# A change to a kernel

A Trainium2 kernel in Tile. Each change is traced through the code before it is run; then its result is given, and at the end why.

## The inputs

From the reference program:

~~~python
kernel_name = 'mk_xattn_ffn_d2_seqx_r4_0f458c'
~~~

The reference program's inputs, by name, type and shape:

~~~text
x: float32 [16, 512, 256]
ctx_1024: float32 [16, 1601, 256]
mask_BxS2_if1: int32 [16, 1601]
L0_xattn_q_w: float32 [256, 256]
L0_xattn_q_b: float32 [256]
L0_xattn_k_w: float32 [256, 256]
L0_xattn_k_b: float32 [256]
L0_xattn_v_w: float32 [256, 256]
L0_xattn_v_b: float32 [256]
L0_xattn_o_w: float32 [256, 256]
L0_xattn_o_b: float32 [256]
L0_ffn_wf: float32 [256, 256]
L0_ffn_uf: float32 [256, 256]
L0_ffn_bf: float32 [256]
L0_ffn_wi: float32 [256, 256]
L0_ffn_ui: float32 [256, 256]
L0_ffn_bi: float32 [256]
L0_ffn_wc: float32 [256, 256]
L0_ffn_uc: float32 [256, 256]
L0_ffn_bc: float32 [256]
L0_ffn_wo: float32 [256, 256]
L0_ffn_uo: float32 [256, 256]
L0_ffn_bo: float32 [256]
L0_ffn_in_c: float32 [256]
L1_xattn_W_q: float32 [256, 256]
L1_xattn_b_q: float32 [256]
L1_xattn_W_k: float32 [256, 256]
L1_xattn_b_k: float32 [256]
L1_xattn_W_v: float32 [256, 256]
L1_xattn_b_v: float32 [256]
L1_xattn_W_o: float32 [256, 256]
L1_xattn_b_o: float32 [256]
L1_ffn_Wg: float32 [8, 256]
L1_ffn_W1: float32 [8, 256, 1024]
L1_ffn_b1: float32 [8, 1024]
L1_ffn_W2: float32 [8, 1024, 256]
L1_ffn_b2: float32 [8, 256]
~~~

## The kernel

This version passes the check below. Parts that the changes do not touch are left out, as marked.

~~~python
import math
from contextlib import ExitStack
from types import SimpleNamespace
import numpy as np
import concourse.bass as bass
import concourse.tile as tile
from concourse import mybir
from concourse._compat import with_exitstack
from concourse.ap import dram_disjoint_views
F32 = mybir.dt.float32
F32R = mybir.dt.float32r
I32 = mybir.dt.int32
AF = mybir.ActivationFunctionType
ALU = mybir.AluOpType
AX = mybir.AxisListType
PSUM = bass.MemoryType.PSUM
DRAM = bass.MemoryType.DRAM
P = 128
D = 256
DS = D + 2
NOWHERE = 1 << 20
H = 16
HD = 16
NG = 4
S = 512
NQ = S // P
SK = 1601
SKP = 1604
NPT = 10
WIN = 64
BW = P + WIN
E = 8
HID = 1024
NEG = -1.0e30
EPS = 1e-5
BQ0, BK0, BV0, BQ1, BK1, BV1, BG, CIN, KROW, QROW, B1 = 0, 4, 8, 10, 12, 14, 16, 22, 24, 25, 26
NCOL = B1 + E * (HID // P)
RO0, RO1, RFO, RB2 = 0, 256, 512, 768
NROW = RB2 + E * D
C_ID, C_UT, C_IOTA = 0, 128, 256
NCST = C_IOTA + E
C_COS, C_SIN, C_BAND, C_CAP = 0, 512, 1024, 1216
NCST0 = C_CAP + BW
def _capacity(tokens):
    return int(round(2 * tokens * 1.05 / E))
@with_exitstack
def tile_kernel(ctx: ExitStack, tc: tile.TileContext, a, out):
    nc = tc.nc
    B = out.shape[0]
    T = B * S
    CAP = _capacity(T)
    NTE = -(-CAP // P)
    CAPP = NTE * P
    const = ctx.enter_context(tc.tile_pool(name="const", bufs=1))
    dram = ctx.enter_context(tc.tile_pool(name="dram", bufs=1, space=DRAM))
    cst = const.tile([P, NCST], F32)
# ... lines 57 to 60 left out
    cols = const.tile([P, NCOL], F32)
    nc.sync.dma_start(out=cols, in_=a["cols"])
    rows = const.tile([1, RB2], F32)
    nc.sync.dma_start(out=rows, in_=a["rows"][:, 0:RB2])
    ones = const.tile([P, P], F32)
    nc.vector.memset(ones, 1.0)
    mhalf = const.tile([P, NQ], F32)
    nc.vector.memset(mhalf, -0.5)
    one_row = ones[0:1, :]
    bg_half = const.tile([P, 4], F32)
    nc.vector.tensor_scalar_mul(bg_half, cols[:, BG : BG + 4], 0.5)
    cu = const.tile([P, NQ, D], F32)
    qscale = const.tile([P, B], F32)
    slots = dram.tile([E * CAPP, DS], F32)
    x1_d = [dram.tile([P, NQ, D], F32, name=f"x1_d{b}") for b in range(B)]
    xnT_d = [dram.tile([P, 2, S], F32, name=f"xnT_d{b}") for b in range(B)]
    x3_d = [dram.tile([P, NQ, D], F32, name=f"x3_d{b}") for b in range(B)]
    def layernorm_stats(pool, x_t, mo, qs):
        for q in qs:
            st = pool.tile([P, 6], F32, name="st")
            nc.vector.bn_stats(st, x_t[:, q, :])
            nc.vector.bn_aggr(mo[:, q, :], st)
    def normalize(pool, o, x_t, mo, engine=nc.gpsimd):
        nc.vector.tensor_scalar_add(mo[:, :, 1], mo[:, :, 1], EPS)
        rs = pool.tile([P, NQ], F32, name="rs")
        nc.gpsimd.tensor_tensor(rs, mo[:, :, 1], mhalf, ALU.pow)
        for q in range(NQ):
            engine.tensor_scalar(
                o[:, q, :], x_t[:, q, :], mo[:, q, 0:1], rs[:, q : q + 1], ALU.subtract, ALU.mult
            )
    def fold_bias(pool, ps, bo, b_v, w_o, b_o):
        bvb = pool.tile([P, 2, P], F32, name="bvb", bufs=1)
# ... lines 93 to 99 left out
        nc.tensor.matmul(
            ps[:, 0:D], lhsT=one_row, rhs=rows[:, b_o : b_o + D], start=False, stop=True
        )
        nc.vector.tensor_copy(bo, ps[:, 0:D])
    ks_d = [dram.tile([H // 2, P, SKP], F32, name=f"ks_d{i}") for i in range(2)]
    kd_d = [dram.tile([H // 2, P, SKP], F32, name=f"kd_d{i}") for i in range(2)]
    qs_d = [dram.tile([H // 2, P, S], F32, name=f"qs_d{i}") for i in range(2)]
    m_d = dram.tile([B, SKP], F32, name="m_d")
    kept = const.tile([P, 2, -(-SK // P), B // 2], F32)
    rcnt = const.tile([P, B], F32)
    first_weights = [const.tile([P, 2, D], F32, name=f"{n}_w") for n in ("wk1", "wfo", "wq1")]
    wk1, wfo, wq1 = first_weights
    parts = ((0, 402), (402, 402), (804, 400), (1204, 400))
    def stacked(t_d, m, r):
        return t_d[4 * m : 4 * m + 4].rearrange("p (h r d) n -> (p h) r d n", h=2, r=4)[:, r]
    def key_pieces(pool, bank, bufs, pieces=2):
        st = {}
        KN = SKP // pieces
        def split(x, name, n):
            hi = pool.tile([P, n], F32, name=f"{name}hi", bufs=bufs.get(name, 2))
            lo = pool.tile([P, n], F32, name=f"{name}lo", bufs=bufs.get(name, 2))
            nc.vector.tensor_single_scalar(
                hi.bitcast(I32), x.bitcast(I32), -4096, op=ALU.bitwise_and
            )
            nc.gpsimd.tensor_sub(lo, x, hi)
            return hi, lo
        def mask_rows(b):
            st[b, "keep"] = pool.tile([P, SKP], F32, name="keep", bufs=1)
            nc.sync.dma_start(out=st[b, "keep"], in_=m_d[b : b + 1, :].to_broadcast([P, SKP]))
        def load(b, m, i):
            c0, n = parts[i]
            ck = pool.tile([P, 2, bufs.get("ck", S)], F32, name="ck" if "ck" in bufs else "ctxT", bufs=1 if "ck" in bufs else 2)
            nc.sync.dma_start(out=ck[:, :, 0:n], in_=a["ctxT"][b, :, :, c0 : c0 + n])
            st[b, m, i] = ck
        def project(b, m, i):
            c0, n = parts[i]
            ck = st.pop((b, m, i))
            if i == 0:
                st[b, m, "k"] = pool.tile([P, P + SKP], F32, name="kc", bufs=bufs.get("kc", 2))
                nc.gpsimd.memset(st[b, m, "k"][:, 0:P], 0.0)
                st[b, m, "sum"] = pool.tile([P, 4], F32, name="ksum")
# ... lines 141 to 159 left out
        def mean(b, m):
            t = pool.tile([P, 1], F32, name="kmean")
            nc.vector.tensor_reduce(t, st.pop((b, m, "sum")), AX.X, ALU.add, negate=True)
            nc.vector.tensor_mul(t, t, rcnt[:, b : b + 1])
            st[b, m, "mean"] = t
        def part_of(h, o=0):
            return slice(o + h * KN, o + (h + 1) * KN)
        def fill(b, m, h):
            u = pool.tile([P, KN], F32, name="u", bufs=1)
            nc.gpsimd.tensor_scalar(
                u, st[b, "keep"][:, part_of(h)], 1.0, st[b, m, "mean"], ALU.subtract, ALU.mult
            )
            st[b, m, "u"] = u
        def add(b, m, h):
            k = st[b, m, "k"][:, part_of(h, P)]
            nc.vector.scalar_tensor_tensor(
                k, k, cols[:, BK1 + m : BK1 + m + 1], st.pop((b, m, "u")), ALU.add, ALU.add
            )
        def halve(b, m, h):
            st[b, m, h, "halves"] = split(st[b, m, "k"][:, part_of(h, P)], "k", KN)
        def store(b, m, h):
            hi, lo = st.pop((b, m, h, "halves"))
            for r, t in ((0, hi), (2, hi), (1, lo), (3, lo)):
                nc.sync.dma_start(out=stacked(ks_d[b % 2], m, r)[:, :, part_of(h)], in_=t)
        def differ(b, m, h):
            k = st[b, m, "k"]
            u = pool.tile([P, KN], F32, name="u", bufs=1)
            nc.gpsimd.tensor_sub(u, k[:, part_of(h, P)], k[:, part_of(h)])
            st[b, m, "u"] = u
        def halve_d(b, m, h):
            st[b, m, h, "halves"] = split(st.pop((b, m, "u")), "k", KN)
        def store_d(b, m, h):
            hi, lo = st.pop((b, m, h, "halves"))
            for r, t in ((0, hi), (2, hi), (1, lo), (3, lo)):
                nc.sync.dma_start(out=stacked(kd_d[b % 2], m, r)[:, :, part_of(h)], in_=t)
        return SimpleNamespace(
# ... lines 196 to 208 left out
    with ExitStack() as l0:
        wp = l0.enter_context(tc.tile_pool(name="w0", bufs=1))
        pool = l0.enter_context(tc.tile_pool(name="l0", bufs=2))
        psum = l0.enter_context(tc.tile_pool(name="ps0", bufs=1, space=PSUM))
        l0.enter_context(tc.manual_schedule())
        def bank():
            return psum.tile([P, S], F32, name="x", tag="x", bufs=2)
        def weight(name, shape):
            t = wp.tile(shape, F32, name=name)
            nc.sync.dma_start(out=t, in_=a[name])
            return t
        state = {}
        def load_x(b):
            x_t = pool.tile([P, NQ, D], F32, name="x_t")
            nc.sync.dma_start(out=x_t, in_=a["x"][b])
            state[b]["x"] = x_t
        def load(b):
            ctxT = pool.tile([P, 2, S], F32, name="ctxT")
            nc.sync.dma_start(out=ctxT, in_=a["ctxT"][b, :, :, 0:S])
            state[b] = {"ctx": ctxT}
            load_x(b)
# ... lines 230 to 238 left out
        bq_s = wp.tile([P, 4], F32)
        nc.vector.tensor_scalar_mul(bq_s, cols[:, BQ0 : BQ0 + 4], HD**-0.5)
        zero = pool.tile([P, S], F32, name="rot")
        nc.gpsimd.memset(zero, 0.0)
        fill = pool.tile([P, S], F32, name="r")
        nc.vector.tensor_copy(fill, cols[:, QROW : QROW + 1].to_broadcast([P, S]))
        k_d = [dram.tile([NG, P, S], F32, name=f"k_d{i}") for i in range(2)]
        q_d = [dram.tile([NG, P, S], F32, name=f"q_d{i}") for i in range(2)]
        raw_d = [dram.tile([NG, P, S], F32, name=f"raw_d{i}") for i in range(2)]
        rec_d = [dram.tile([H, S], F32, name=f"rec0_d{i}") for i in range(2)]
        nm_d = [dram.tile([HD, P], F32, name=f"nm0_d{i}") for i in range(NG)]
# ... lines 250 to 254 left out
        def load_first_weights():
            for w, name in zip(first_weights, ("wk1", "wfo", "wq1")):
                nc.sync.dma_start(out=w, in_=a[name])
        gates = weight("gates", [P, 6, 2, D])
        uo = weight("uo", [P, 2, D])
        b_out = wp.tile([P, D], F32)
# ... lines 261 to 263 left out
        bo = wp.tile([P, D], F32)
        flat = slots.rearrange("(p r) d -> p (r d)", p=P)
        empty = wp.tile([P, 2, DS], F32)
        nc.gpsimd.memset(empty, 0.0)
        nc.gpsimd.memset(empty[:, :, D + 1 : DS].bitcast(I32), NOWHERE)
        def clear(c):
            nc.sync.dma_start(
                out=flat[:, 2 * c * DS : 2 * (c + 1) * DS],
                in_=empty.rearrange("p r d -> p (r d)"),
            )
        NCH = -(-SK // P)
        n4 = 4 * B
        mask = {}
        def load_masks():
            n = n4
            mask_i = wp.tile([n, SKP // 4], I32)
# ... lines 280 to 282 left out
            by_chunk = wp.tile([nb * NCH, 2, P], I32)
# ... lines 284 to 295 left out
        def count_masks():
            n, mask_i = n4, mask["i"]
            keep = wp.tile([n, SKP // 4], F32)
# ... lines 299 to 301 left out
            count = wp.tile([n, 1], F32)
            nc.vector.tensor_reduce(count, keep, AX.X, ALU.add)
            own = wp.tile([n, B], F32)
            nc.vector.tensor_reduce(
                own, ident[0:n, 0:n].rearrange("p (b r) -> p b r", r=4), AX.X, ALU.add
            )
            dg = wp.tile([n, B], F32)
            nc.vector.tensor_scalar_mul(dg, own, count)
            mask["dg"] = dg
        def apply_masks():
            n, dg = n4, mask["dg"]
            ps = bank()
            nc.tensor.matmul(ps[:, 0:B], lhsT=ones[0:n, :], rhs=dg, start=True, stop=True)
            nc.vector.tensor_scalar(qscale, ps[:, 0:B], 1.0, HD**-0.5, ALU.min, ALU.mult)
            nc.vector.tensor_single_scalar(rcnt, ps[:, 0:B], 1.0, op=ALU.max)
            nc.vector.reciprocal(rcnt, rcnt)
            nb = B // 2
            none = wp.tile([P, B], F32)
            nc.vector.tensor_scalar(none, qscale, -(HD**0.5), 1.0, ALU.mult, ALU.add)
            kc = wp.tile([nb * NCH, 2, P], F32)
# ... lines 322 to 324 left out
            for i in range(2):
                t = tp[:, i * P : i * P + nb * NCH]
                nc.tensor.transpose(t, kc[:, i, :], ident[0 : nb * NCH, 0 : nb * NCH])
                nc.vector.tensor_tensor(
                    kept[:, i],
                    t.rearrange("p (c b) -> p c b", b=nb),
                    none[:, None, i * nb : (i + 1) * nb].to_broadcast([P, NCH, nb]),
                    ALU.max,
                )
        vts = [[wp.tile([P, 2, H, 32], F32, name=f"v0_{i}{c}") for c in range(2)] for i in range(2)]
# ... lines 335 to 338 left out
        def at(when, fn, *args):
            jobs.append((when, len(jobs), fn, args))
        def stats(b, p):
            if p == 0:
                state[b]["mo"] = pool.tile([P, NQ, 2], F32, name="mo")
            layernorm_stats(pool, state[b]["x"], state[b]["mo"], (2 * p, 2 * p + 1))
        def norm(b, engine=nc.gpsimd):
            x_n = pool.tile([P, NQ, D], F32, name="x_n", bufs=2)
            normalize(pool, x_n, state[b]["x"], state[b].pop("mo"), engine)
            state[b]["x_n"] = x_n
        def add_bias(b):
            x_t = state[b]["x"]
            nc.gpsimd.tensor_add(x_t, x_t, bo[:, None, :].to_broadcast([P, NQ, D]))
        def turn(key, b, k):
            if k == 0:
                state[b][key] = pool.tile([P, 2, S], F32, name=key, bufs=1)
            tp = bank()
            for q in range(NQ):
                nc.tensor.transpose(
                    tp[:, q * P : (q + 1) * P], state[b]["x_n"][:, q, k * P : (k + 1) * P], ident
                )
            nc.scalar.copy(state[b][key][:, k, :], tp)
        def project(b, what, m):
# ... lines 362 to 375 left out
            r = pool.tile([P, S], F32, name="r")
            nc.scalar.activation(r, ps, AF.Identity, bias=bias, scale=mult)
            rot = pool.tile([P, S], F32, name="rot")
# ... lines 379 to 387 left out
        def rope(b, what, m):
            r, rot = state[b].pop(("r", what, m))
            engine = nc.gpsimd if b else nc.vector
            engine.tensor_mul(r, r, cos)
            engine.tensor_mul(rot, rot, sin)
            engine.tensor_add(r, r, rot)
            t_d = (k_d if what == "k" else q_d)[b % 2]
            rows_d = t_d[2 * m : 2 * m + 2].rearrange("g (j s) n -> (g j) s n", s=32)
            for i in range(2):
                nc.sync.dma_start(
                    out=rows_d[:, 8 * i : 8 * i + 8, :], in_=r[64 * i : 64 * i + 64, :]
                )
        def slot(b, g):
            for what, t_d in (("k", k_d), ("q", q_d)):
                t = pool.tile([P, S], F32, name=f"{what}T", bufs=4)
                nc.sync.dma_start(out=t, in_=t_d[b % 2][g])
                state[b][what, g] = t
# ... lines 405 to 421 left out
        def head_tile():
            return psum.tile([P, 2, 256], F32, name="s", tag="s", bufs=5)
        def maxima(b, g, half):
            qT, kT = state[b]["q", g], state[b]["k", g]
            if half == 0:
                state[b]["nm", g] = pool.tile([P, HD], F32, name="nm")
            nm = state[b]["nm", g]
            sc = [head_tile() for j in range(4)]
            for i in range(2):
                q = 2 * half + i
                lo = WIN if q == 0 else 0
                for j in range(4):
                    r0 = 32 * j
                    nc.tensor.matmul(
                        sc[j][:, i, lo:BW],
                        lhsT=qT[r0 : r0 + 32, q * P : (q + 1) * P],
                        rhs=kT[r0 : r0 + 32, q * P - WIN + lo : (q + 1) * P],
                        start=True,
                        stop=True,
                    )
            for i in range(2):
                q = 2 * half + i
                lo = WIN if q == 0 else 0
                for j in range(4):
                    tmp = pool.tile([P, BW], F32, name="tmp")
                    nc.vector.tensor_tensor_reduce(
                        out=tmp[:, lo:],
                        in0=sc[j][:, i, lo:BW],
                        in1=band[:, lo:],
                        scale=1.0,
                        scalar=NEG,
                        op0=ALU.add,
                        op1=ALU.max,
                        accum_out=nm[:, 4 * j + q : 4 * j + q + 1],
                    )
        def shift(b, g):
            ps = bank()
            nc.tensor.matmul(
                ps[0:HD, 0:P], lhsT=state[b].pop(("nm", g)), rhs=ident, start=True, stop=True
            )
            nmT = pool.tile([HD, P], F32, name="nmT")
            nc.scalar.mul(nmT, ps[0:HD, 0:P], -1.0)
            nc.sync.dma_start(out=nm_d[g], in_=nmT)
            nc.sync.dma_start(
                out=state[b]["q", g][HD:P:32, :],
                in_=nm_d[g].rearrange("(j q) p -> j (q p)", j=4),
            )
        def width_of(c):
            return BW if c < NQ - 1 else P
        def scores(b, g, half):
            qT, kT = state[b]["q", g], state[b]["k", g]
            sc = [head_tile() for j in range(4)]
            for i in range(2):
                c = 2 * half + i
                w = width_of(c)
                for j in range(4):
                    r0 = 32 * j
                    nc.tensor.matmul(
                        sc[j][:, i, 0:w],
                        lhsT=kT[r0 : r0 + 32, c * P : (c + 1) * P],
                        rhs=qT[r0 : r0 + 32, c * P : c * P + w],
                        start=True,
                        stop=True,
                    )
            state[b]["pt", g, half] = []
            for j in range(4):
                pt = pool.tile([P, 2, BW], F32, name="pt", bufs=10)
                for i, w in ((slice(0, 2), BW),) if half == 0 else ((0, BW), (1, P)):
                    t, c = pt[:, i, 0:w], cap[:, 0:w]
                    if half == 0:
# ... lines 492 to 495 left out
        def values(b, g, half):
            if half == 0:
                state[b]["pv"] = psum.tile([P, S], F32, name="pv", tag="pv", bufs=1)
# ... lines 499 to 512 left out
            if half:
                raw = pool.tile([P, S], F32, name="raw")
                nc.scalar.copy(raw, pv)
                nc.sync.dma_start(out=raw_d[b % 2][g], in_=raw)
        RS = H * S // P
        def recip_a(b):
            den = pool.tile([P, RS], F32, name="den", bufs=1)
            rows_d = raw_d[b % 2].rearrange("g (j s) n -> (g j) s n", s=32)
            nc.sync.dma_start(
                out=den, in_=rows_d[:, HD, :].rearrange("h (r s) -> h r s", s=RS)
            )
            comp = pool.tile([P, 2, S], F32, name="comp", bufs=1)
            for m in range(2):
                nc.sync.dma_start(out=comp[:, m, :], in_=rows_d[8 * m : 8 * m + 8, 0:HD, :])
            state[b]["den"], state[b]["comp"] = den, comp
        def recip_b(b):
            den = state[b].pop("den")
            nc.vector.reciprocal(den, den)
            nc.sync.dma_start(
                out=rec_d[b % 2].rearrange("h (r s) -> h r s", s=RS), in_=den
            )
            rb = pool.tile([P, 2, S], F32, name="rb", bufs=1)
# ... lines 535 to 539 left out
            state[b]["rb"] = rb
        def divide(b):
            comp, rb = state[b]["comp"], state[b]["rb"]
            for m in range(2):
                nc.gpsimd.tensor_mul(comp[:, m, :], comp[:, m, :], rb[:, m, :])
        def out_proj(b, p):
# ... lines 546 to 557 left out
            po = pool.tile([P, 2 * D], F32, name="po")
# ... lines 559 to 561 left out
        def finish(b):
            nc.sync.dma_start(out=x1_d[b], in_=state[b]["x"])
            norm(b)
        def keep_xT(b):
            nc.sync.dma_start(out=xnT_d[b], in_=state[b]["x1T"])
        def gate(b, n, m):
            o = state[b].setdefault(
                ("o", n), pool.tile([P, 2, S], F32, name=f"gate{n}", bufs=1) if m == 0 else None
# ... lines 570 to 582 left out
            if n < 2:
                bias = bg_half[:, 2 * n + m : 2 * n + m + 1]
            else:
                bias = cols[:, BG + 4 + m : BG + 5 + m]
            nc.scalar.activation(o[:, m, :], ps, AF.Tanh, bias=bias, scale=0.5 if n < 2 else 1.0)
        def step(b, p):
            f, i_, g_ = (state[b]["o", n] for n in range(3))
            c = state["c"]
            if p == 0:
                nc.vector.scalar_tensor_tensor(f, f, 1.0, c, ALU.add, ALU.mult)
                return
            nc.vector.scalar_tensor_tensor(i_, i_, 1.0, g_, ALU.add, ALU.mult)
            nc.gpsimd.tensor_add(f, f, i_)
            c2 = pool.tile([P, 2, S], F32, name="c_t")
            nc.gpsimd.tensor_scalar_mul(c2, f, 0.5)
            state["c"] = c2
            del state[b]
        c_t = pool.tile([P, 2, S], F32, name="c_t")
# ... lines 601 to 606 left out
        for b in range(B):
            s0 = b * T0
            if b:
                at(s0 - 55 if b > 1 else -50, load, b)
            for m in range(2):
                at(s0 - 43 + 2 * m, project, b, "k", m)
                at(s0 - 41 + 3 * m, rope, b, "k", m)
                at(s0 - 39.5 + m, turn, "xT", b, m)
                at(s0 - 35 + 2 * m, project, b, "q", m)
                at(s0 - 33 + 2 * m, rope, b, "q", m)
                at(s0 - 19 + 2 * m, project_v, b, m)
            for p in range(2):
                at(s0 - 51 + 2 * p, stats, b, p)
            at(s0 - 48, norm, b, nc.gpsimd if b else nc.vector)
            for g in range(NG):
                at(s0 - 20 + 8 * g, slot, b, g)
                for half in range(2):
                    at(s0 - 14 + 8 * g + 4 * half, maxima, b, g, half)
                    at(s0 + 8 * g + 4 * half, scores, b, g, half)
                    at(s0 + 8 * g + 4 * half + 3.9, values, b, g, half)
                at(s0 - 8 + 8 * g, shift, b, g)
            s1 = s0 + T0
            last = b == B - 1
            at(s1 + 3, recip_a, b)
            at(s1 + 6, recip_b, b)
            at(s1 + 9.2, load_x, b)
            o = s1 + (10 if last else 13.5)
            at(o, divide, b)
            at(o + 1, add_bias, b)
            for p in range(2):
                at(o + 3.5 + 2 * p, out_proj, b, p)
                at(o + 5.5 + 2 * p, stats, b, p)
            at(o + 8.5, finish, b)
            for k in range(2):
                at(o + 13.5 + k, turn, "x1T", b, k)
            at(o + 16, keep_xT, b)
            o = s1 + (26 if last else 33)
            for n in range(3):
                for m in range(2):
                    at(o + 4 * n + 2 * m, gate, b, n, m)
            for i in range(2):
                at(o + 11 + 2 * i, step, b, i)
# ... lines 649 to 692 left out
                ps.rearrange("p (q d) -> p q d", q=2),
                b_out[:, None, :].to_broadcast([P, 2, D]),
            )
    with ExitStack() as l1:
        wp = l1.enter_context(tc.tile_pool(name="w1", bufs=1))
        psum = l1.enter_context(tc.tile_pool(name="ps1", bufs=1, space=PSUM))
        l1.enter_context(tc.manual_schedule())
        def bank():
            return psum.tile([P, S], F32, name="m", tag="m", bufs=3)
        def weight1(name, shape):
            t = wp.tile(shape, F32, name=name)
            nc.sync.dma_start(out=t, in_=a[name])
            return t
        wv1 = weight1("wv1", [P, 2, D])
        wo1 = weight1("wo1", [P, 2, D])
        wg = weight1("wg", [P, 2, E])
        bo = wp.tile([P, D], F32)
        hp = l1.enter_context(tc.tile_pool(name="held", bufs=1))
        pool = l1.enter_context(tc.tile_pool(name="l1", bufs=2))
        VW = HD + 1
        vts = [hp.tile([P, 2, H * VW + 16], F32, name=f"vt{i}") for i in range(7)]
        for t in vts:
            nc.gpsimd.memset(t, 0.0)
        NCH = -(-SK // P)
        PER = NG * NCH
        LEAD = 18
        negmax = hp.tile([P, NQ, P], F32)
        nc.vector.memset(negmax, 0.0)
        shift = hp.tile([P, S], F32)
        tokens = hp.tile([P, B, NQ], I32)
        nc.gpsimd.iota(tokens, pattern=[[S, B], [1, NQ]], base=0, channel_multiplier=NQ)
        seen = hp.tile([P, 2, E], F32)
        nc.vector.memset(seen, 0.0)
        jobs = []
        def at(when, fn, *args):
            jobs.append((when, len(jobs), fn, args))
        def kn_of(c):
            return min(P, SK - c * P)
        state = {b: {} for b in range(B)}
        def load_x(b):
            x_t = pool.tile([P, NQ, D], F32, name="x_t", bufs=1)
            nc.sync.dma_start(out=x_t, in_=x1_d[b])
            xnT = pool.tile([P, 2, S], F32, name="xnT", bufs=1)
            nc.sync.dma_start(out=xnT, in_=xnT_d[b])
            state[b].update(x=x_t, xnT=xnT)
        def hidden(b, p):
            x_t, xnT = state[b]["x"], state[b]["xnT"]
            ps = bank()
            for i in range(2):
                q = 2 * p + i
                for k in range(2):
                    nc.tensor.matmul(
                        ps[:, i * D : (i + 1) * D],
                        lhsT=xnT[:, k, q * P : (q + 1) * P],
                        rhs=wfo[:, k, :],
                        start=(k == 0),
                        stop=(k == 1),
                    )
            hs = pool.tile([P, 2 * D], F32, name="hs")
# ... lines 752 to 756 left out
        def stats(b, p):
            if p == 0:
                state[b]["mo"] = pool.tile([P, NQ, 2], F32, name="mo")
            layernorm_stats(pool, state[b]["x"], state[b]["mo"], (2 * p, 2 * p + 1))
        def norm(b, x_n):
            normalize(pool, x_n, state[b]["x"], state[b].pop("mo"))
            state[b]["x_n"] = x_n
        def norm2(b):
            x_t = state[b]["x"]
            norm(b, pool.tile([P, NQ, D], F32, name="x_n", bufs=1))
            nc.gpsimd.tensor_add(x_t, x_t, bo[:, None, :].to_broadcast([P, NQ, D]))
        def store_x3(b):
            nc.sync.dma_start(out=x3_d[b], in_=state[b]["x"])
        def turn(key, b, k):
            if k == 0:
                state[b][key] = pool.tile([P, 2, S], F32, name="xT", bufs=1)
            tp = bank()
            for q in range(NQ):
                nc.tensor.transpose(
                    tp[:, q * P : (q + 1) * P], state[b]["x_n"][:, q, k * P : (k + 1) * P], ident
                )
            nc.scalar.copy(state[b][key][:, k, :], tp)
        def project_q(b, m):
# ... lines 780 to 789 left out
            qc = pool.tile([P, S], F32, name="qc", bufs=1)
# ... lines 791 to 794 left out
        def store_q(b, m):
            hi, lo = state[b].pop(("qc", m))
            for r, t in ((0, hi), (1, hi), (2, lo), (3, lo)):
                nc.sync.dma_start(out=stacked(qs_d[b % 2], m, r), in_=t)
        keys = key_pieces(pool, bank, {})
        def load_v(b, p):
            c0 = 2 * p * P
            n = min(2 * P, SKP - c0)
            cv = pool.tile([P, 2, 2 * P], F32, name="cv", bufs=2)
            nc.sync.dma_start(out=cv[:, :, 0:n], in_=a["ctxT"][b, :, :, c0 : c0 + n])
            state[b]["cv", p] = cv
        def project_v(b, p):
            cv = state[b].pop(("cv", p))
            ps = bank()
            n = 0
# ... lines 810 to 831 left out
            )
        kst, qst, pms = {}, {}, {}
        def load_ks(b, p):
            kst[b, p] = pool.tile([P, SKP], F32R, name="ks", bufs=3)
            nc.sync.dma_start(out=kst[b, p].bitcast(F32), in_=ks_d[b % 2][p])
        def load_qs(b, g):
            qst[b, g] = pool.tile([P, 2, S], F32R, name="qs", bufs=3)
            nc.sync.dma_start(
                out=qst[b, g].bitcast(F32),
                in_=qs_d[b % 2][2 * g : 2 * g + 2].rearrange("h p n -> p h n"),
            )
        def max_pair(b, i):
            g, r = divmod(i, 32)
            jp, r = divmod(r, 16)
            q, part = divmod(r, 4)
            if i % 32 == 0:
                pms[b, g] = pool.tile([P, NQ, 4, 4], F32, name="pm")
            qs, ks = qst[b, g], kst[b, 2 * g + jp]
            k0, n = parts[part]
            scs = [bank() for jj in range(2)]
            for jj, sc in enumerate(scs):
                r0 = 64 * jj
                nc.tensor.matmul(
                    sc[:, 0:n],
                    lhsT=qs[r0 : r0 + 64, jp, q * P : (q + 1) * P],
                    rhs=ks[r0 : r0 + 64, k0 : k0 + n],
                    start=True,
                    stop=True,
                )
            for jj, sc in enumerate(scs):
                nc.vector.tensor_reduce(
                    pms[b, g][:, q, 2 * jp + jj, part : part + 1], sc[:, 0:n], AX.X, ALU.max
                )
        def shift_a(b, g):
            nc.vector.tensor_reduce(
                negmax[:, :, 0:P:32], pms.pop((b, g)), AX.X, ALU.max, negate=True
            )
        def shift_b(b, g):
            ps = bank()
            for q in range(NQ):
                nc.tensor.matmul(
                    ps[:, q * P : (q + 1) * P],
                    lhsT=negmax[:, q, :],
                    rhs=ident,
                    start=True,
                    stop=True,
                )
            nc.scalar.copy(shift, ps)
        kds = {}
        runs = ((0, 3), (3, 6), (6, 9), (9, 11), (11, NCH))
        def load_kd(b, g, i):
            c0, c1 = runs[i]
            n = min(c1 * P, SKP) - c0 * P
            t = pool.tile([P, 2, 3 * P], F32R, name="kd", bufs=4)
            nc.sync.dma_start(
                out=t.bitcast(F32)[:, :, 0:n],
                in_=kd_d[b % 2][2 * g : 2 * g + 2, :, c0 * P : c0 * P + n].rearrange(
                    "h p n -> p h n"
                ),
            )
            for c in range(c0, c1):
                kds[b, g, c] = t, (c - c0) * P
        RS = H * S // P
        def gather(b, g, pv):
            raw = pool.tile([P, S], F32, name="raw", bufs=1)
            nc.scalar.copy(raw, pv)
            nc.scalar.dma_start(out=raw_d[b % 2][g], in_=raw)
        def recip_a(b):
            den = pool.tile([P, RS], F32, name="den", bufs=1)
            rows_d = raw_d[b % 2].rearrange("g (j s) n -> (g j) s n", s=32)
            nc.sync.dma_start(out=den, in_=rows_d[:, HD, :].rearrange("h (r s) -> h r s", s=RS))
            comp = pool.tile([P, 2, S], F32, name="comp", bufs=1)
            for m in range(2):
                nc.sync.dma_start(out=comp[:, m, :], in_=rows_d[8 * m : 8 * m + 8, 0:HD, :])
            state[b]["den"], state[b]["comp"] = den, comp
            x_t = pool.tile([P, NQ, D], F32, name="x3_t", bufs=1)
            nc.sync.dma_start(out=x_t, in_=x3_d[b])
            state[b]["x"] = x_t
        def recip_b(b):
            den = state[b].pop("den")
            nc.vector.reciprocal(den, den)
            nc.sync.dma_start(out=rec_d[b % 2].rearrange("h (r s) -> h r s", s=RS), in_=den)
        def recip_c(b):
            rb = pool.tile([P, 2, S], F32, name="rb", bufs=1)
            for m in range(2):
                nc.sync.dma_start(
                    out=rb[:, m, :],
                    in_=rec_d[b % 2][8 * m : 8 * m + 8, None, :].to_broadcast([8, HD, S]),
                )
            state[b]["rb"] = rb
        def divide(b, m):
            comp, rb = state[b]["comp"], state[b]["rb"]
            nc.gpsimd.tensor_mul(comp[:, m, :], comp[:, m, :], rb[:, m, :])
        def out_proj(b, p):
            comp, x_t = state[b]["comp"], state[b]["x"]
            ps = bank()
# ... lines 928 to 939 left out
        def norm3(b):
            nc.sync.dma_start(out=out[b], in_=state[b]["x"])
            row = pool.tile([P, NQ, DS], F32, name="row", bufs=2)
            norm(b, row[:, :, 0:D])
            nc.gpsimd.tensor_copy(row[:, :, D + 1 : DS].bitcast(I32), tokens[:, b, :, None])
            state[b]["row"] = row
        def gate(b):
            x3T = state[b]["x3T"]
            ps = bank()
            for q in range(NQ):
                for k in range(2):
                    nc.tensor.matmul(
                        ps[:, q * E : (q + 1) * E],
                        lhsT=x3T[:, k, q * P : (q + 1) * P],
                        rhs=wg[:, k, :],
                        start=(k == 0),
                        stop=(k == 1),
                    )
            lg = pool.tile([P, NQ, E], F32, name="lg", bufs=1)
            nc.vector.tensor_copy(lg.rearrange("p q e -> p (q e)"), ps[:, 0 : NQ * E])
            red = pool.tile([P, NQ], F32, name="red", bufs=1)
            nc.vector.tensor_reduce(red, lg, AX.X, ALU.max)
            nc.vector.tensor_sub(lg, lg, wide(red))
            nc.scalar.activation(lg, lg, AF.Exp)
            state[b]["prob"], state[b]["red"] = lg, red
        def wide(t):
            return t[:, :, None].to_broadcast([P, NQ, E])
        io = iota_e[:, None, :].to_broadcast([P, NQ, E])
        def choose(b, ch):
            prob = state[b]["prob"]
            if ch == 0:
                red = state[b].pop("red")
                nc.vector.tensor_reduce(red, prob, AX.X, ALU.add)
                nc.vector.reciprocal(red, red)
                nc.vector.tensor_mul(prob, prob, wide(red))
                state[b]["top"] = pool.tile([P, 2, NQ], F32, name="top", bufs=2)
                state[b]["first"] = pool.tile([P, 2, NQ], F32, name="first", bufs=1)
                state[b]["hot"] = pool.tile([P, 2, NQ, E], F32, name="hot", bufs=1)
            tmp = pool.tile([P, NQ, E], F32, name="tmp", bufs=1)
            top, first, hot = (state[b][k][:, ch] for k in ("top", "first", "hot"))
            nc.vector.tensor_reduce(top, prob, AX.X, ALU.max)
            nc.vector.tensor_tensor(tmp, prob, wide(top), ALU.is_equal)
            nc.vector.tensor_mul(tmp, tmp, io)
            nc.vector.tensor_reduce(first, tmp, AX.X, ALU.min)
            nc.vector.tensor_tensor(hot, wide(first), io, ALU.is_equal)
            if ch == 0:
                nc.vector.scalar_tensor_tensor(prob, hot, -2.0, prob, ALU.mult, ALU.add)
        def count(b):
# ... lines 988 to 991 left out
            hot_f = hot.rearrange("p c q e -> p (c q e)")
            nc.tensor.matmul(ps[:, 0:n], lhsT=upper, rhs=hot_f, start=True, stop=False)
            for q in range(NQ - 1):
                nc.tensor.matmul(
                    before[:, :, q + 1 :, :],
                    lhsT=ones,
                    rhs=hot[:, :, q : q + 1, :].to_broadcast([P, 2, NQ - 1 - q, E]),
                    start=False,
                    stop=False,
                )
            nc.tensor.matmul(ps[:, n : 2 * n], lhsT=ones, rhs=hot_f, start=False, stop=True)
            counts = pool.tile([P, 2 * n], F32, name="counts", bufs=1)
            nc.vector.tensor_copy(counts, ps[:, 0 : 2 * n])
            state[b]["counts"] = counts
        def rank(b):
            ps, hot = state[b].pop("counts"), state[b].pop("hot")
            n = 2 * NQ * E
            before = ps[:, 0:n].rearrange("p (c q e) -> p c q e", c=2, q=NQ)
            now = pool.tile([P, 2, E], F32, name="now", bufs=1)
            nc.vector.tensor_reduce(
                now, ps[:, n : 2 * n].rearrange("p (c q e) -> p c e q", c=2, q=NQ), AX.X, ALU.add
            )
            nc.vector.tensor_add(now, now, seen)
            t4 = pool.tile([P, 2, NQ, E], F32, name="t4", bufs=1)
            pos = pool.tile([P, 2, NQ], F32, name="pos", bufs=1)
            nc.vector.tensor_add(t4, before, seen[:, :, None, :].to_broadcast([P, 2, NQ, E]))
            nc.vector.tensor_mul(t4, t4, hot)
            nc.vector.tensor_reduce(pos, t4, AX.X, ALU.add)
            t3 = pool.tile([P, NQ, E], F32, name="tmp", bufs=1)
            nc.vector.tensor_mul(t3, hot[:, 1], now[:, 0, None, :].to_broadcast([P, NQ, E]))
            nc.vector.tensor_copy(seen, now)
            state[b].update(pos=pos, beside=t3)
        def place(b):
            pos, first = state[b].pop("pos"), state[b].pop("first")
            room = pool.tile([P, 2, NQ], F32, name="room", bufs=1)
            nc.vector.tensor_copy(room[:, 0, :], pos[:, 0, :])
            nc.vector.tensor_reduce(room[:, 1, :], state[b].pop("beside"), AX.X, ALU.add)
            nc.vector.tensor_add(room[:, 1, :], room[:, 1, :], pos[:, 1, :])
            nc.vector.tensor_single_scalar(room, room, float(CAP), op=ALU.is_lt)
# ... lines 1031 to 1033 left out
            nc.vector.tensor_scalar(
                first, first, float(CAPP), float(E * CAPP - NOWHERE), ALU.mult, ALU.add
            )
            nc.vector.tensor_add(pos, pos, first)
            nc.vector.tensor_mul(pos, pos, room)
            put = pool.tile([P, 2, NQ], I32, name="put", bufs=2)
            nc.vector.tensor_single_scalar(put, pos, float(NOWHERE), op=ALU.add)
            state[b]["put"] = put
        def weigh(b, ch):
            row, top = state[b]["row"], state[b]["top"]
            nc.gpsimd.tensor_copy(row[:, :, D : D + 1], top[:, ch, :, None])
        views = dram_disjoint_views(slots, 2 * NQ)
        def dispatch(b, ch, q):
            i = ch * NQ + q
            nc.gpsimd.indirect_dma_start(
                out=slots[:, :] if i == 0 else views[i][:, :],
                out_offset=bass.IndirectOffsetOnAxis(ap=state[b]["put"][:, ch, q : q + 1], axis=0),
                in_=state[b]["row"][:, q, :],
                in_offset=None,
                bounds_check=E * CAPP - 1,
                oob_is_err=False,
            )
        probs, banks = {}, {}
        pvs = {}
        def score(b, g, c, jp):
            kn = kn_of(c)
            if c == 0 and jp == 0:
                banks[b, g] = [psum.tile([P, S], F32, name="e", tag="e", bufs=4) for j in range(4)]
                for j, sc in enumerate(banks[b, g]):
                    r0 = 32 * j
                    nc.tensor.matmul(
                        sc,
                        lhsT=ones[r0 : r0 + 32, :],
                        rhs=shift[r0 : r0 + 32, :],
                        start=True,
                        stop=True,
                    )
            kd, o = kds[b, g, c]
            scs = banks[b, g][2 * jp : 2 * jp + 2]
            for jj, sc in enumerate(scs):
                r0 = 64 * jj
                nc.tensor.matmul(
                    sc[0:kn, :],
                    lhsT=kd[r0 : r0 + 64, jp, o : o + kn],
                    rhs=qst[b, g][r0 : r0 + 64, jp, :],
                    start=False,
                    stop=True,
                    skip_group_check=True,
                )
            for jj, sc in enumerate(scs):
                pt = pool.tile([P, S], F32, name="pt", bufs=NPT)
                nc.scalar.activation(pt[0:kn, :], sc[0:kn, :], AF.Exp)
                probs[b, g, c, 2 * jp + jj] = pt
        def value(n, part):
            b, r = divmod(n, PER)
            g, c = divmod(r, NCH)
            kn = kn_of(c)
            first, last = c == 0 and part.start == 0, c == NCH - 1 and part.stop == S
            if first:
                pvs[b, g] = psum.tile([P, S], F32, name="pv", tag="pv", bufs=1)
            pv = pvs[b, g]
            for j in range(4):
                v0 = (4 * g + j) * VW
                nc.tensor.matmul(
                    pv[32 * j : 32 * j + 32, part],
                    lhsT=vts[c // 2][0:kn, c % 2, v0 : v0 + 32],
                    rhs=probs[b, g, c, j][0:kn, part],
                    start=first,
                    stop=last,
                )
            if last:
                gather(b, g, pvs.pop((b, g)))
        for b in range(B):
            s0 = b * PER
# ... lines 1108 to 1121 left out
                ),
            ):
                if b == 0:
                    continue
                for i in range(4):
                    at(s0 + os[i] - 5, keys.load, b, m, i)
                    at(s0 + os[i], keys.project, b, m, i)
                at(s0 + o[0], keys.mean, b, m)
                for h in range(2):
                    at(s0 + o[1 + 4 * h], keys.fill, b, m, h)
                    at(s0 + o[2 + 4 * h], keys.add, b, m, h)
                    at(s0 + o[3 + 4 * h], keys.halve, b, m, h)
                    at(s0 + o[4 + 4 * h], keys.store, b, m, h)
                    at(s0 + od[3 * h], keys.differ, b, m, h)
                    at(s0 + od[1 + 3 * h], keys.halve_d, b, m, h)
                    at(s0 + od[2 + 3 * h], keys.store_d, b, m, h)
            at(s0 - 71, load_x, b)
            for p, o in enumerate((-64, -62)):
                at(s0 + o, hidden, b, p)
            for p, o in enumerate((-57, -55)):
                at(s0 + o, stats, b, p)
            at(s0 - 55, norm2, b)
            at(s0 - 50, store_x3, b)
            for k, o in enumerate((-29, -27)):
                at(s0 + o, turn, "x2T", b, k)
            for m, o in enumerate((-25, -14)):
                at(s0 + o, project_q, b, m)
                at(s0 + o + 1, store_q, b, m)
            for p, o in enumerate((-8, -5, -3, -1, 3, 5, 8)):
                at(s0 + o - 5, load_v, b, p)
                at(s0 + o, project_v, b, p)
            for g in range(NG):
                first = s0 - LEAD + g * NCH
                at(first - 3, load_qs, b, g)
                at(first - 5, load_ks, b, 2 * g)
                at(first, load_ks, b, 2 * g + 1)
                last = first + NCH - 1
                at(last, shift_a, b, g)
                at(last + 1, shift_b, b, g)
                for i, (c, _) in enumerate(runs):
                    at(s0 + g * NCH + c - 6, load_kd, b, g, i)
            s1 = s0 + PER
            d = 2 if b < B - 1 else 0
            at(s1 + 2 + d, recip_a, b)
            at(s1 + 5 + d, recip_b, b)
            at(s1 + 6 + 1.5 * d, recip_c, b)
            for m in range(2):
                at(s1 + 8 + 1.5 * d, divide, b, m)
            for p, o in enumerate((10, 12)):
                at(s1 + o + 1.5 * d, out_proj, b, p)
            for p, o in enumerate((12, 14)):
                at(s1 + o + 1.5 * d, stats, b, p)
            at(s1 + 14 + 1.5 * d, norm3, b)
            for k, o in enumerate((18, 20)):
                at(s1 + o + 1.5 * d, turn, "x3T", b, k)
            at(s1 + 21 + 1.5 * d, gate, b)
            at(s1 + 23 + 1.5 * d, choose, b, 0)
            at(s1 + 25 + 1.5 * d, choose, b, 1)
            at(s1 + 34, count, b)
            at(s1 + 34, rank, b)
            at(s1 + 36, place, b)
            for ch in range(2):
                at(s1 + 36 + 9 * ch, weigh, b, ch)
                for q in range(NQ):
                    at(s1 + 37 + 9 * ch + 2 * q, dispatch, b, ch, q)
        at(-61.5, lambda: fold_bias(pool, bank(), bo, BV1, wo1, RO1))
        jobs.sort(key=lambda x: (x[0], x[1]))
        todo = iter(jobs)
        job = next(todo)
        for n in range(-84, B * PER + 60):
            bm, r = divmod(n + LEAD, PER)
            pairs = []
            if 0 <= bm < B and n + LEAD >= 0:
                g, s = divmod(r, NCH)
                i0 = 32 * g + 2 * s + s // 2
                pairs = list(range(i0, i0 + 2 + s % 2))
            live = 0 <= n < B * PER
            if live:
                b, r = divmod(n, PER)
                g, c = divmod(r, NCH)
                score(b, g, c, 0)
            three = len(pairs) == 3
            halves = [slice(0, S // 2), slice(S // 2, S)] if three else [slice(0, S)]
            if pairs:
                max_pair(bm, pairs[0])
            for i, part in enumerate(halves):
                if 1 <= n <= B * PER:
                    value(n - 1, part)
# ... lines 1210 to 1217 left out
    with ExitStack() as l2:
        pool = l2.enter_context(tc.tile_pool(name="moe", bufs=2))
        psum = l2.enter_context(tc.tile_pool(name="ps2", bufs=2, space=PSUM))
        l2.enter_context(tc.manual_schedule())
        NH = HID // P
        rows_o = out.rearrange("b p q d -> (b p q) d")
        olds = [pool.tile([P, 4, D], F32, name=f"old{i}", bufs=1) for i in range(2)]
# ... lines 1225 to 1232 left out
        def fetch(e):
            w1 = pool.tile([P, 2, HID], F32, name="w1")
            nc.sync.dma_start(out=w1, in_=a["w1"][e])
            w2 = pool.tile([P, NH, D], F32, name="w2")
            nc.sync.dma_start(out=w2, in_=a["w2"][e])
            b2 = pool.tile([P, D], F32, name="b2")
            nc.sync.dma_start(
                out=b2,
                in_=a["rows"][:, RB2 + e * D : RB2 + (e + 1) * D].to_broadcast([P, D]),
            )
            weights[e] = w1, w2, b2
        def load(i):
            e, t0, t1 = blocks[i]
            r0 = e * CAPP + t0 * P
            xe = pool.tile([P, 4, DS], F32, name="xe", bufs=3)
            nc.sync.dma_start(
                out=xe[:, 0 : t1 - t0, :],
                in_=slots[r0 : r0 + (t1 - t0) * P, :].rearrange("(t p) d -> p t d", p=P),
            )
            inputs[i] = xe
        def turn(i):
            e, t0, t1 = blocks[i]
            xeT = pool.tile([P, 2, 512], F32, name="xeT")
            n = (t1 - t0) * P
            for k in range(2):
                tp = psum.tile([P, 512], F32, name="tp", tag="tp")
                for t in range(t1 - t0):
                    nc.tensor.transpose(
                        tp[:, t * P : (t + 1) * P], inputs[i][:, t, k * P : (k + 1) * P], ident
                    )
                nc.vector.tensor_copy(xeT[:, k, 0:n], tp[:, 0:n])
            return xeT
        def token_of(i, t):
            return bass.IndirectOffsetOnAxis(
                ap=inputs[i][:, t, D + 1 : DS].bitcast(I32), axis=0
            )
        def hidden(i, xeT):
            e, t0, t1 = blocks[i]
            n = (t1 - t0) * P
            hT = pool.tile([P, NH, 512], F32, name="hT")
            for m in range(NH):
                ps = psum.tile([P, 512], F32, name="h", tag="h", bufs=3)
# ... lines 1275 to 1296 left out
        def output(i, hT):
            e, t0, t1 = blocks[i]
            for t in range(t1 - t0):
                ps = psum.tile([P, 512], F32, name="y", tag="y", bufs=3)
# ... lines 1301 to 1308 left out
                y_t = pool.tile([P, D], F32, name="y_t", bufs=4)
# ... lines 1310 to 1322 left out
        for i in range(2):
            load(i)
        xeT = turn(0)
        for i, (e, t0, t1) in enumerate(blocks):
            hT = hidden(i, xeT)
            if t0 == 0 and e + 1 < E:
# ... lines 1329 to 1331 left out
            if i + 1 < len(blocks):
                xeT = turn(i + 1)
            output(i, hT)
def _kparts(w):
    return np.ascontiguousarray(w.reshape(-1, P, w.shape[-1]).transpose(1, 0, 2))
def _columns(v):
    return v.reshape(-1, P).T
def _halves(v):
    return v.reshape(2, 8, 2, 8, *v.shape[1:]).swapaxes(1, 2).reshape(v.shape)
def _both(v):
    return np.concatenate([_columns(_halves(v)), _columns(_halves(v).reshape(4, -1)[[1, 0, 3, 2]])], 1)
def _constants():
# ... lines 1344 to 1352 left out
    c0[:, C_COS : C_COS + S] = np.tile(np.cos(ang), (P // 8, 1))
    c0[:, C_SIN : C_SIN + S] = np.tile(np.sin(ang), (P // 8, 1))
# ... lines 1355 to 1360 left out
def _layout(i):
    g = {k: np.asarray(v) for k, v in i.items()}
    f = np.float32
    B = g["x"].shape[0]
# ... lines 1365 to 1369 left out
    cols = np.concatenate(
        [
# ... lines 1372 to 1381 left out
            _columns(np.tile(np.eye(32, dtype=f)[HD + 1], 4)),
            _columns(np.tile(np.eye(32, dtype=f)[HD], 4)),
# ... lines 1384 to 1417 left out
def kernel(**inputs):
# ... lines 1419 to 1421 left out
    B = arrays["x"].shape[0]
    nc = bacc.Bacc("TRN2", target_bir_lowering=False, num_devices=1)
    aps = {
        k: nc.dram_tensor(f"in_{k}", v.shape, mybir.dt.from_np(v.dtype), kind="ExternalInput").ap()
        for k, v in arrays.items()
    }
    out = nc.dram_tensor("out", (B, P, NQ, D), F32, kind="ExternalOutput").ap()
# ... lines 1429 to 1434 left out
~~~

## The check

Each version is built for the chip and then run in the instruction-level simulator with its race detector on. The run must end, and the outputs must be finite and agree with the reference within bounds. A version can fail by a data race, a semaphore race, a deadlock, NaN or inf, wrong values, a read of memory that it has not written, or a refusal by the build. The simulator fills memory that was never written with NaN and refuses most reads of bytes that still belong to an earlier tile. Tile gives a tile its slot at its first write; tiles of one tag take their slots in the order in which the code first writes them, while other ready work may be reordered; a deadlock over slots is found when the kernel is built. The race detector takes semaphore waits and drains, with what follows from them, as order. Queue order serves between TensorE's matmuls and transposes, except in the row-tile case below; on another engine it does not order a compute instruction's write after an earlier compute instruction's read, whatever the distance. It also counts as data races, when nothing orders them, two engines on one PSUM bank and 32-partition quadrant, reads included; two matmuls from different row tiles of one tiling mode into one bank and quadrant; and two Pool instructions in which different Q7 cores both read or both write the same 16 partitions, the cores being counted from each operand's start partition. A wait on an engine's compute instruction covers its earlier compute instructions. Most reads of SBUF or PSUM bytes last written under another tensor's name are refused, padding included.

## Change 1, to the kernel above

~~~diff
--- before.py
+++ after.py
@@ -718,7 +718,9 @@
         LEAD = 18
         negmax = hp.tile([P, NQ, P], F32)
         nc.vector.memset(negmax, 0.0)
-        shift = hp.tile([P, S], F32)
+        shift = hp.tile([P, S], F32R)
+        ones_r = hp.tile([P, P], F32R)
+        nc.vector.memset(ones_r.bitcast(F32), 1.0)
         tokens = hp.tile([P, B, NQ], I32)
         nc.gpsimd.iota(tokens, pattern=[[S, B], [1, NQ]], base=0, channel_multiplier=NQ)
         seen = hp.tile([P, 2, E], F32)
@@ -863,9 +865,13 @@
                     pms[b, g][:, q, 2 * jp + jj, part : part + 1], sc[:, 0:n], AX.X, ALU.max
                 )
         def shift_a(b, g):
-            nc.vector.tensor_reduce(
-                negmax[:, :, 0:P:32], pms.pop((b, g)), AX.X, ALU.max, negate=True
-            )
+            nm = pool.tile([P, NQ, 4], F32, name="nm")
+            nc.vector.tensor_reduce(nm, pms.pop((b, g)), AX.X, ALU.max, negate=True)
+            hi, lo = negmax[:, :, 0:P:32], negmax[:, :, 1:P:32]
+            nc.vector.tensor_single_scalar(
+                hi.bitcast(I32), nm.bitcast(I32), -4096, op=ALU.bitwise_and
+            )
+            nc.vector.tensor_sub(lo, nm, hi)
         def shift_b(b, g):
             ps = bank()
             for q in range(NQ):
@@ -1063,7 +1069,7 @@
                     r0 = 32 * j
                     nc.tensor.matmul(
                         sc,
-                        lhsT=ones[r0 : r0 + 32, :],
+                        lhsT=ones_r[r0 : r0 + 32, :],
                         rhs=shift[r0 : r0 + 32, :],
                         start=True,
                         stop=True,
@@ -1147,36 +1153,35 @@
             for m, o in enumerate((-25, -14)):
                 at(s0 + o, project_q, b, m)
                 at(s0 + o + 1, store_q, b, m)
-            for p, o in enumerate((-8, -5, -3, -1, 3, 5, 8)):
+            for p, o in enumerate((-8, -6, -3, -1, 3, 5, 8)):
                 at(s0 + o - 5, load_v, b, p)
                 at(s0 + o, project_v, b, p)
             for g in range(NG):
                 first = s0 - LEAD + g * NCH
-                at(first - 3, load_qs, b, g)
-                at(first - 5, load_ks, b, 2 * g)
-                at(first, load_ks, b, 2 * g + 1)
+                at(first - 8, load_qs, b, g)
+                at(first - 6, load_ks, b, 2 * g)
+                at(first - 2, load_ks, b, 2 * g + 1)
                 last = first + NCH - 1
                 at(last, shift_a, b, g)
                 at(last + 1, shift_b, b, g)
                 for i, (c, _) in enumerate(runs):
                     at(s0 + g * NCH + c - 6, load_kd, b, g, i)
             s1 = s0 + PER
-            d = 2 if b < B - 1 else 0
-            at(s1 + 2 + d, recip_a, b)
-            at(s1 + 5 + d, recip_b, b)
-            at(s1 + 6 + 1.5 * d, recip_c, b)
+            at(s1 + 2, recip_a, b)
+            at(s1 + 5, recip_b, b)
+            at(s1 + 6, recip_c, b)
             for m in range(2):
-                at(s1 + 8 + 1.5 * d, divide, b, m)
+                at(s1 + 8, divide, b, m)
             for p, o in enumerate((10, 12)):
-                at(s1 + o + 1.5 * d, out_proj, b, p)
+                at(s1 + o, out_proj, b, p)
             for p, o in enumerate((12, 14)):
-                at(s1 + o + 1.5 * d, stats, b, p)
-            at(s1 + 14 + 1.5 * d, norm3, b)
+                at(s1 + o, stats, b, p)
+            at(s1 + 14, norm3, b)
             for k, o in enumerate((18, 20)):
-                at(s1 + o + 1.5 * d, turn, "x3T", b, k)
-            at(s1 + 21 + 1.5 * d, gate, b)
-            at(s1 + 23 + 1.5 * d, choose, b, 0)
-            at(s1 + 25 + 1.5 * d, choose, b, 1)
+                at(s1 + o, turn, "x3T", b, k)
+            at(s1 + 23, gate, b)
+            at(s1 + 25, choose, b, 0)
+            at(s1 + 27, choose, b, 1)
             at(s1 + 34, count, b)
             at(s1 + 34, rank, b)
             at(s1 + 36, place, b)
~~~

### Trace

1. The diff, hunk by hunk.
- `shift` becomes F32R. A new `ones_r` [128,128] F32R (512 bytes per partition, pool `held`) is memset on VectorE.
- `shift_a` reduces into a new tile `nm` [P,4,4], then writes `negmax` columns 0,32,64,96 (hi) and 1,33,65,97 (lo).
- The seed matmul in `score` takes `lhsT=ones_r`; it writes tag `e`, four banks.
- `project_v` p=1 moves from -5 to -6, and its `load_v` from -10 to -11.
- `load_qs` moves from first-3 to first-8, `load_ks` 2g from first-5 to first-6, and `load_ks` 2g+1 from first to first-2. Tags `qs` and `ks` have 3 bufs each; DRAM tiles are `qs_d` and `ks_d`.
- The tail jobs lose `d`. `gate` and `choose` go to s1+23, 25, 27.

2. F32R seed operands. `ones_r` is written by `nc.vector.memset(ones_r.bitcast(F32), 1.0)` before any job, under its own name. `shift` is written in full by `nc.scalar.copy(shift, ps)`, [128,512], before its reads. Both matmul operands are now F32R, so dtypes are not mixed. Row groups 0, 32, 64 and 96 write four different banks through `banks[b, g][j]`, so no two row tiles of these seed matmuls meet in one bank. This is sound on the printed lines.

3. Is the hi/lo split exact enough? `nm` is the negated maximum, [P,4,4], matching `negmax[:, :, 0:P:32]` (128/32 = 4 columns per q). The mask -4096 clears 12 low mantissa bits, and lo = nm - hi. `shift_b` transposes `negmax[:, q, :]`, so row 32j holds hi and row 32j+1 holds lo. A 32-row ones contraction gives hi+lo. Columns 2..31 stay zero from the memset. The value is kept. `nm` is fully written before both reads, and in `shift_a` every operation is on VectorE, where Tile adds the waits. Growth is 512 bytes plus 2 × 64 bytes. Because parts of the pools are left out, the total cannot be formed.

4. The `shift` overwrite. `shift_b(b,g)` runs at s0-18+13g+13 = s0+13g-5. The seed that reads it runs at n = s0+13g, and the preceding seed ran at s0+13g-13. Those times are untouched, so each seed sees its own group.

5. `ks` slots. `load_ks(2g)` at first-6 takes the slot of 2g-3, whose last max pair is at about first-14. `load_ks(2g+1)` at first-2 takes the slot of 2g-2. Pair index 15 of the group before falls near trip first-7. Both are after the last reader in code order, so no slot cycle arises. Whether `ks_d` is stored by s0-24 for g=0 depends partly on offsets in left-out lines 1108 to 1121; that is not guessed.

6. `qs` slots. `load_qs(b,g)` is now at s0-18+13g-8 = s0+13g-26. It reuses the slot of g-3, whose last reader is `score` with c=12 at s0+13(g-3)+12 = s0+13g-27. That is one trip before, so the slot rotation still works.

7. Who writes the bytes that `load_qs` reads? The read is `qs_d[b % 2][2 * g : 2 * g + 2]`. The writer is `store_q`, through `stacked(qs_d[b % 2], m, r)`, which covers `t_d[4 * m : 4 * m + 4]`. So m=0 writes entries 0..3 (groups 0, 1) and m=1 writes entries 4..7 (groups 2, 3). The job lines are `for m, o in enumerate((-25, -14))` with `store_q` at o+1, so the stores come at s0-24 and s0-13. Against that:
- g=2: first = s0+8, load at s0+0, store at s0-13. In order.
- g=3: load at s0+13. In order.
- g=1: first = s0-5, load at s0-13, reading entries 2..3 stored at s0-24. In order.
- g=0: first = s0-18, load at s0-26. The store is at s0-24, and even `project_q` is at s0-25.
Before the change this load stood at s0-21, after the store.

8. Can the job loop put the order right? `jobs.sort(key=lambda x: (x[0], x[1]))` orders by time, so -26 comes before -25 and -24. The consuming lines 1210 to 1217 are left out, but jobs are taken from one iterator `todo` over that sorted list. The load is therefore traced before the store. Tile derives dependencies from the traced accesses: a load before the store becomes a write-after-read edge, with no wait that brings the data.

9. First trip, b=0, g=0. `load_qs(0,0)` at -26 reads `qs_d[0][0:2]`. `qs_d[0]` is a DRAM tile of the `dram` pool, and its only printed writer is `store_q`, defined in this layer. The queries come from `x2T`, turned at -29 and -27 and projected from -25, so no earlier stage could hold them. These bytes were never written when the load runs. For b=1 the same applies to `qs_d[1]`; b=2 would read b=0's queries.

10. Remaining places. `load_v` p=1 at s0-11 and `project_v` at s0-6 keep load before use, and `cv` has 2 bufs: p=2 is loaded at s0-8 into p=0's slot, which is read at s0-8 by `project_v` p=0. Job index decides that tie, and p=0's project is appended earlier, so the reader comes first. p=3's load at s0-6 comes after p=1's project at s0-6, again by index. Overwriting `vts[1]` (chunks 2, 3) at s0-6 follows the preceding batch's value of chunk 3 at about s0-9. In the tail, `recip_a` at s1+2 follows the `gather` issued with value n-1 = s1-1 in trip s1, and Tile orders its DRAM read. `choose` at s1+27 precedes `count` at s1+34.

11. Weighing. The types, the split and the slot rotations close. The fault is `load_qs(b, 0)` at s0-26 ahead of `store_q(b, 0)` at s0-24. It is certain on every schedule and is met before any score of this layer. It should appear as a read of never-written DRAM. The less likely form is the NaN fill being noticed only once it reaches the matmul.

Verdict before the run: it reads memory that it has not written, or goes out of bounds (chance of passing: 3 in 100).

### Result

The version produced NaN or inf.

~~~text
NonfiniteError: qs_d0_127 has 131072 nan elements, 100%
~~~

## Trying a fix

Steps 7 and 9 found it: `load_qs` for b=0, g=0 precedes its store. `qs_d0` in the message is `qs_d[0]`, and 131072 is the 2 × 128 × 512 elements read. The repair must place that load after s0-24 and before s0-18.

~~~diff
--- before.py
+++ after.py
@@ -1159,5 +1159,5 @@
             for g in range(NG):
                 first = s0 - LEAD + g * NCH
-                at(first - 8, load_qs, b, g)
+                at(first - 5, load_qs, b, g)
                 at(first - 6, load_ks, b, 2 * g)
                 at(first - 2, load_ks, b, 2 * g + 1)
~~~

For g=0 the load now stands at s0-23, after the store at s0-24 and before the first max pair at s0-18. Groups 1 to 3 move later too and stay behind their stores; the slot's previous reader at s0+13g-27 still precedes each load. No space is added. The remaining risk is `load_ks` at s0-24 for later batches, whose store offsets are left out, and the first fault may have hidden that. Chance of passing: 82 in 100.

The patched version passed the check.

The pass confirms that `load_qs` at s0-23, behind the store at s0-24, cures the fault in the simulator; the patched version was not run on a chip. The try says that the load must come after s0-24, but a tie at s0-24 would do too: `store_q` is appended before `load_qs` and `jobs.sort` settles ties by index, so `first - 6` would also put the store first. Only group 0 needed the move. The patch gives up three of the five units by which the change advanced this load, for all four groups. The feared `load_ks` fault did not appear, but that hunk was not tested alone.

## Why change 1 failed

The deciding rule is the code's job order together with Tile's dependencies following traced order. Jobs are sorted by time, so a load placed before its store gets only an edge that makes the store wait for the load; no wait brings it the data. In the starting kernel, `first - 3` protected this read: it put group 0 at s0-21. By the code a chip would be harmed too: group 0 would use leftover DRAM bytes as queries.

The trace in hindsight. The cause was reached: steps 7 to 9 decided it. Step 11 placed the fault rightly, in "a read of never-written DRAM": the message names a DRAM tile and no matmul operand, so the form that step 11 held less likely did not occur. What missed is the class in the verdict: the check reported the NaN fill as a `NonfiniteError`, not as a read of unwritten memory.

Step 8 leaned on the left-out loop that takes the jobs; the result bears out the sorted order. Step 10 leaned on left-out lines of `project_v` for which `vts` tile is written. The pass of the patched version supports, for the simulator and only together, the F32R seed, the hi/lo split, the `ks` slots, the moved `project_v` and the tail offsets. Step 6 judged the `qs` slots at `first - 8`; the patched version loads at `first - 5`, so its pass does not test that reading.

To carry over. When a change moves DRAM loads earlier by one common offset, compare the load of every group, above all the one with the smallest margin (here group 0), with the job that stores those bytes. Tile orders accesses as traced, so a load placed before its store gets no wait for the data.
